# A change to a kernel

A Trainium2 kernel in Tile. Each change is traced through the code before it is run; then its result is given, and at the end why.

## The kernel

This version passes the check below. Parts that the changes do not touch are left out, as marked.

~~~python
import math
from contextlib import ExitStack
from functools import partial
import concourse.bass as bass
import concourse.tile as tile
from concourse import mybir
from concourse.masks import make_identity
from concourse._compat import with_exitstack
F32 = mybir.dt.float32
BF16 = mybir.dt.bfloat16
I32 = mybir.dt.int32
AF = mybir.ActivationFunctionType
ALU = mybir.AluOpType
AX = mybir.AxisListType
PSUM = bass.MemoryType.PSUM
DRAM = bass.MemoryType.DRAM
P = 128
H = 4
D = 32
BAND = 16
EPS = 1e-5
NEG = -1e38
NT = 4
GA = 8
GB = 16
RUN = 32
SAFE = 30.0
LARGE = 1e20
EXP_SET = "natural_log_exp_and_others"
class Consts:
    pass
def load_constants(ctx, tc, x, t_wiT, t_woT, f_wiT, f_woT, w1T, w2T, cols, rows):
    nc = tc.nc
    B, T, FB, C = x.shape
    k = Consts()
    k.NI = w1T.shape[1] // P
    const = ctx.enter_context(tc.tile_pool(name="const", bufs=1))
    k.const = const
    k.cols = const.tile([P, 16], F32, name="cols_sb")
    nc.sync.dma_start(k.cols, cols)
    k.rows = const.tile([P, 3, C], F32, name="rows_sb")
    for i in range(3):
        nc.sync.dma_start(k.rows[:, i, :], rows[i : i + 1, :].partition_broadcast(P).squeeze(1))
    def weight(src, n, name):
        t = const.tile([P, n], F32, name=name)
        nc.scalar.dma_start(t, src)
        return t
# ... lines 48 to 50 left out
    k.w2T = const.tile([P, k.NI, C], F32, name="w2T_sb")
    nc.scalar.dma_start(k.w2T, w2T.rearrange("(j p) c -> p j c", p=P))
    k.ident = const.tile([P, P], F32, name="ident")
    make_identity(nc, k.ident)
    k.mhalf = const.tile([P, NT], F32, name="mhalf")
    nc.vector.memset(k.mhalf, -0.5)
    dram = ctx.enter_context(tc.tile_pool(name="dram", bufs=1, space=DRAM))
    k.x1 = [dram.tile([T, FB, C], F32, name=f"x1_{b}") for b in range(B)]
    return k
def shifted_path(tc, k, x, out):
    nc = tc.nc
    B, T, FB, C = x.shape
    NI = k.NI
    NC_T = T // P
    scale = 1.0 / math.sqrt(D)
    with ExitStack() as ctx:
        gconst = ctx.enter_context(tc.tile_pool(name="gconst", bufs=1))
        xpool = ctx.enter_context(tc.tile_pool(name="gx", bufs=3))
        work = ctx.enter_context(tc.tile_pool(name="gwork", bufs=3))
        small = ctx.enter_context(tc.tile_pool(name="gsmall", bufs=6))
        ps_s = ctx.enter_context(tc.tile_pool(name="gps_s", bufs=2, space=PSUM))
        ps = ctx.enter_context(tc.tile_pool(name="gps", bufs=4, space=PSUM))
        ident_b = gconst.tile([P, P], BF16, name="ident_b")
        nc.vector.tensor_copy(ident_b, k.ident)
        mask_t = gconst.tile([P, 3, P], BF16, name="mask_t")
# ... lines 76 to 81 left out
        mask_f = gconst.tile([P, NT, P], BF16, name="mask_f")
# ... lines 83 to 89 left out
        for i in (2, 7):
            t = gconst.tile([P, 1], F32, name=f"bqs{i}")
            nc.vector.tensor_scalar_mul(t, k.cols[:, i : i + 1], scale)
            bqs.append(t)
        def col(i):
            return k.cols[:, i : i + 1]
        def norm_transposed(src, w_col, b_col):
            stats = small.tile([P, NT, 6], F32, name="stats")
            mv = small.tile([P, NT, 2], F32, name="mv")
# ... lines 99 to 101 left out
            rstd = small.tile([P, NT], F32, name="rstd")
            nc.gpsimd.tensor_scalar(rstd, mv[:, :, 1], EPS, None, ALU.add)
            nc.gpsimd.tensor_tensor(rstd, rstd, k.mhalf, ALU.pow)
            xh = work.tile([P, NT, C], F32, name="xh")
            xp = ps.tile([P, NT * P], F32, name="xp", tag="ps")
# ... lines 107 to 111 left out
            xnT = work.tile([P, NT * P], F32, name="xnT")
            nc.scalar.activation(xnT, xp, AF.Identity, bias=col(b_col), scale=col(w_col))
            return xnT
        def attention(src, dst, which, banks, mask, exp_after):
# ... lines 116 to 118 left out
            qp = ps.tile([P, NT * P], F32, name="qp", tag="ps")
            nc.tensor.matmul(qp, wi[:, 0:C], xnT, start=True, stop=True)
            qT = work.tile([P, NT * P], F32, name="qT")
            nc.scalar.activation(qT, qp, AF.Identity, bias=bqs[which], scale=scale)
            kp = ps.tile([P, NT * P], F32, name="kp", tag="ps")
            nc.tensor.matmul(kp, wi[:, C : 2 * C], xnT, start=True, stop=True)
            kT = work.tile([P, NT * P], F32, name="kT")
            nc.scalar.activation(kT, kp, AF.Identity, bias=col(c0 + 3), scale=1.0)
            vp = ps.tile([P, NT, C], F32, name="vp", tag="ps")
# ... lines 128 to 131 left out
            v = work.tile([P, NT, C], F32, name="v")
            nc.vector.tensor_copy(v, vp)
            pT = {}
            for bi, (rows_, _) in enumerate(banks):
                nb = sum(len(ks) for _, _, ks in rows_)
                nr = len(rows_)
                for hp in range(H // 2):
                    sp = ps_s.tile([P, 2, 512], F32, name="sp")
# ... lines 140 to 153 left out
                    nmax = small.tile([P, 2, nr], F32, name="nmax")
# ... lines 155 to 165 left out
                    p = work.tile([P, 2, nb * P], F32, name="p", tag="p")
                    rsum = small.tile([P, 2, nr], F32, name="rsum")
# ... lines 168 to 192 left out
                    for j in range(2):
                        tp = ps.tile([P, 512], F32, name="tp", tag="ps")
# ... lines 195 to 198 left out
                        t = work.tile([P, nb * P], F32, name="pT", tag="pT", bufs=6)
# ... lines 200 to 204 left out
            op = ps.tile([P, NT * P], F32, name="op", tag="ps")
# ... lines 206 to 215 left out
            oT = work.tile([P, NT * P], F32, name="oT")
            nc.scalar.activation(oT, op, AF.Identity, bias=col(c0 + 4), scale=1.0)
            yp = ps.tile([P, NT, C], F32, name="yp", tag="ps")
# ... lines 219 to 223 left out
        def order_act(ins, after):
            if after is not None:
                tc.add_manual_dep(
                    ins.ins, after.name,
                    mybir.DependencyInfo(mybir.DependencyClass.NoSync, mybir.DependencyReason.DATA),
                    reason="activation tables",
                )
# ... lines 231 to 235 left out
        for b in range(B):
            xv = x[b].rearrange("(o p) f c -> p o f c", p=P)
            x1v = k.x1[b].rearrange("(o p) f c -> p o f c", p=P)
            for f0 in range(0, FB, GA):
                xt = xpool.tile([P, GA, NC_T, C], F32, name="xt", tag="x")
                for o in range(NC_T):
                    nc.sync.dma_start(xt[:, :, o, :], xv[:, o, f0 : f0 + GA, :])
                for g in range(0, GA, seq_per):
                    cur = xt[:, g : g + seq_per].rearrange("p f o c -> p (f o) c")
                    rd = work.tile([P, NT, C], F32, name="rd")
# ... lines 246 to 255 left out
        for b in range(B):
            x1v = k.x1[b].rearrange("t f c -> f t c")
            outv = out[b].rearrange("t f c -> f t c")
            for t0 in range(0, T, GB):
                xt = xpool.tile([P, GB, C], F32, name="xb", tag="x")
                nc.sync.dma_start(xt, x1v[:, t0 : t0 + GB, :])
                x2 = xpool.tile([P, GB, C], F32, name="x2", tag="x2", bufs=2)
# ... lines 263 to 271 left out
                for g in range(0, GB, NT):
                    cur = x2[:, g : g + NT, :]
                    xnT = norm_transposed(lambda i: cur[:, i, :], 10, 11)
                    hT = work.tile([P, NI, NT * P], F32, name="hT", bufs=2)
                    for j in range(NI):
                        hp_ = ps.tile([P, NT * P], F32, name="hp", tag="ps")
# ... lines 278 to 281 left out
                    res = work.tile([P, NT, C], F32, name="res")
# ... lines 283 to 285 left out
                    zp = ps.tile([P, NT, C], F32, name="zp", tag="ps")
# ... lines 287 to 294 left out
def fold(tc, k):
    nc = tc.nc
    const = k.const
    C = P
    scale = 1.0 / math.sqrt(D)
    def col(i):
        return k.cols[:, i : i + 1]
    k.ones = const.tile([P, P], F32, name="ones")
    nc.vector.memset(k.ones, 1.0)
    k.wf, k.wn, k.bq, k.orow = [], [], [], []
    tests = const.tile([P, 6], F32, name="tests")
    with tc.tile_pool(name="foldp", bufs=2) as fp, tc.tile_pool(name="foldps", bufs=1, space=PSUM) as pp:
        for a in range(2):
            c0 = 5 * a
            wi, wo = k.wiT[a], k.woT[a]
            bp = pp.tile([P, 2], F32, name="bp")
            nc.tensor.matmul(bp[:, 0:1], wi[:, 0:C], col(c0 + 1), start=True, stop=True)
            nc.tensor.matmul(bp[:, 1:2], wi[:, 2 * C : 3 * C], col(c0 + 1), start=True, stop=True)
            bq = const.tile([P, 1], F32, name=f"bq{a}")
            nc.vector.tensor_scalar(bq, bp[:, 0:1], col(c0 + 2), scale, ALU.add, ALU.mult)
            bv = fp.tile([P, 1], F32, name="bv")
            nc.vector.tensor_tensor(bv, bp[:, 1:2], col(c0 + 4), ALU.add)
            wf = const.tile([P, 3 * C], F32, name=f"wf{a}")
            nc.vector.tensor_scalar(wf[:, 0:C], wi[:, 0:C], col(c0), scale, ALU.mult, ALU.mult)
            nc.vector.tensor_scalar(wf[:, C : 3 * C], wi[:, C : 3 * C], col(c0), None, ALU.mult)
            wn = const.tile([P, C], F32, name=f"wn{a}")
            nc.vector.tensor_scalar(wn, wo, -1.0, None, ALU.mult)
            bvb = fp.tile([P, P], F32, name="bvb")
            nc.vector.tensor_scalar(bvb, k.ones, bv, None, ALU.mult)
            op = pp.tile([P, C], F32, name="op")
            nc.tensor.matmul(op, bvb, wo, start=True, stop=True)
            orow = const.tile([P, C], F32, name=f"orow{a}")
            nc.vector.tensor_tensor(orow, op, k.rows[:, a, :], ALU.add)
            brp = pp.tile([1, P], F32, name="brp")
            nc.tensor.matmul(brp, bq, k.ident, start=True, stop=True)
            br = fp.tile([1, P], F32, name="br")
            nc.vector.tensor_copy(br, brp)
            gq = pp.tile([P, P], F32, name="gq")
            nc.tensor.matmul(gq, wf[:, 0:C], wf[:, 0:C], start=True, stop=False)
            nc.tensor.matmul(gq, br, br, start=False, stop=True)
            gk = pp.tile([P, P], F32, name="gk")
            nc.tensor.matmul(gk, wf[:, C : 2 * C], wf[:, C : 2 * C], start=True, stop=True)
            gs = fp.tile([P, P], F32, name="gs")
# ... lines 338 to 342 left out
            for j, w in ((1, wf[:, 2 * C : 3 * C]), (2, wo)):
                sq = fp.tile([P, P], F32, name="sq")
# ... lines 345 to 350 left out
        b1p = pp.tile([P, k.NI], F32, name="b1p")
# ... lines 352 to 355 left out
        k.b1 = const.tile([P, k.NI], F32, name="b1")
        nc.vector.tensor_tensor(k.b1, b1p, k.cols[:, 12 : 12 + k.NI], ALU.add)
        k.w1f = const.tile([P, k.NI * P], F32, name="w1f")
        nc.vector.tensor_scalar(k.w1f, k.w1T, col(10), None, ALU.mult)
        tp = pp.tile([P, 6], F32, name="tp")
        nc.tensor.matmul(tp, k.ones, tests, start=True, stop=True)
        ok = fp.tile([P, 6], F32, name="ok")
        for a in range(2):
            nc.vector.tensor_scalar(
                ok[:, 3 * a : 3 * a + 1], tp[:, 3 * a : 3 * a + 1], SAFE * SAFE / (C * (C + 1)), None, ALU.is_le
            )
            nc.vector.tensor_scalar(
                ok[:, 3 * a + 1 : 3 * a + 3], tp[:, 3 * a + 1 : 3 * a + 3], LARGE, None, ALU.is_le
            )
        allok = fp.tile([P, 1], F32, name="allok")
        nc.vector.tensor_reduce(allok, ok, AX.X, ALU.min)
        flag = const.tile([P, 1], I32, name="flag")
        nc.vector.tensor_copy(flag, allok)
    return nc.values_load(flag[0:1, 0:1], min_val=0, max_val=1)
def by_rows(t):
    return t.rearrange("p (t i q) -> p i t q", i=NT, q=D)
def by_tile(t):
    return t.rearrange("p (i t q) -> p i t q", i=NT, q=D)
class Group:
    def __init__(self, path, src, dst, before=None, store=None):
        self.path, self.src, self.dst = path, src, dst
        self.before, self.store = before, store
    def load(self):
        if self.before is not None:
            self.before()
    def bias(self):
        pass
    def statistics(self):
        path, vector = self.path, self.path.vector
        self.mv = path.small.tile([P, NT, 2], F32, name="mv", bufs=16)
        stats = path.small.tile([P, NT, 6], F32, name="stats")
        for i in range(NT):
            vector.bn_stats(stats[:, i, :], self.src()[:, i, :])
        for i in range(NT):
            vector.bn_aggr(self.mv[:, i, :], stats[:, i, :])
    def root(self):
        path, gpsimd = self.path, self.path.gpsimd
        self.rstd = path.small.tile([P, NT], F32, name="rstd", bufs=16)
        gpsimd.tensor_scalar(self.rstd, self.mv[:, :, 1], EPS, None, ALU.add)
        gpsimd.tensor_tensor(self.rstd, self.rstd, path.k.mhalf, ALU.pow)
    def normalize(self):
        path, vector = self.path, self.path.vector
        self.xh = path.work.tile([P, NT, P], F32, name="xh", bufs=2)
        for i in range(NT):
            vector.tensor_scalar(
                self.xh[:, i, :], self.src()[:, i, :], self.mv[:, i, 0:1], self.rstd[:, i : i + 1],
                ALU.subtract, ALU.mult,
            )
    def turn(self):
        path = self.path
        z = path.work.tile([P, H, P], F32, name="z", bufs=2)
        path.vector.transpose(
            z.rearrange("p c (t q) -> p c t q", q=D), self.xh.rearrange("p t (c q) -> p c t q", q=D)
        )
        self.turned = path.dram.tile([H, D, NT, P], F32, name="turned")
        for i in range(NT):
            path.nc.sync.dma_start(self.turned[:, :, i, :].rearrange("c a x -> a c x"), z[rows_of(i)])
    def fetch(self):
        path = self.path
        self.xnT = path.work.tile([P, NT * P], F32, name="xnT")
        path.nc.sync.dma_start(self.xnT, self.turned.rearrange("c a i x -> (c a) (i x)"))
    def first_half(self):
        pass
    def first_function(self):
        pass
    def first_mask(self):
        pass
    def second_half(self):
        pass
    def second_function(self):
        pass
    def second_mask(self):
        pass
    def last_sum(self):
        pass
    def queries_keys(self):
        pass
    def take_query(self):
        pass
    def take_key(self):
        pass
    def values(self):
        pass
    def take_values(self):
        pass
    def weigh(self):
        pass
    def invert(self):
        pass
    def divide(self):
        pass
    def output(self):
        pass
    def finish(self):
        pass
class Attention(Group):
    which = None
    def bias(self):
        self.path.gpsimd.tensor_tensor(
            self.dst(), self.src(), self.path.k.orow[self.which].unsqueeze(1).to_broadcast([P, NT, P]), ALU.add
        )
    def queries_keys(self):
        path = self.path
        wf = path.k.wf[self.which]
        self.qp = path.bank([P, NT * P], "qp")
        product(path, self.qp, wf[:, 0:P], self.xnT)
        self.kp = path.bank([P, NT * P], "kp")
        product(path, self.kp, wf[:, P : 2 * P], self.xnT)
    def take_query(self):
        path = self.path
        self.qT = path.work.tile([P, NT * P], F32, name="qT")
        path.scalar.activation(self.qT, self.qp, AF.Identity, bias=path.k.bq[self.which], scale=1.0)
    def take_key(self):
        path = self.path
        self.kT = path.work.tile([P, NT * P], F32, name="kT")
        path.scalar.copy(self.kT, self.kp)
    def values(self):
        path = self.path
        wv = path.k.wf[self.which][:, 2 * P : 3 * P]
        self.vp = path.bank([P, NT, P], "vp")
        for i in range(NT):
            product(path, self.vp[:, i], self.xnT[:, i * P : (i + 1) * P], wv)
    def take_values(self):
        path = self.path
        self.v = path.work.tile([P, NT, P], F32, name="v")
        path.scalar.copy(self.v, self.vp)
    def invert(self):
        path = self.path
        ln = path.work.tile([P, NT * P], F32, name="ln", bufs=2)
        path.scalar.activation(ln, self.rp, AF.Ln)
        self.r0 = path.work.tile([P, NT * P], F32, name="r0", bufs=2)
        path.scalar.activation(self.r0, ln, AF.Exp, scale=-1.0)
    def invert_exactly(self):
        self.r0 = None
        self.r = self.path.work.tile([P, NT * P], F32, name="ln", bufs=2)
        self.path.vector.reciprocal(self.r, self.rp)
    def divide(self):
        path, vector = self.path, self.path.vector
        if self.r0 is None:
            self.oT = path.work.tile([P, NT * P], F32, name="oT", bufs=2)
            u = path.work.tile([P, NT * P], F32, name="u", bufs=2)
            vector.tensor_tensor(by_rows(u), by_tile(self.op), by_tile(self.r), ALU.mult)
            vector.tensor_scalar(self.oT, u, -1.0, None, ALU.mult)
            return
        t = path.work.tile([P, NT * P], F32, name="t", bufs=2)
        vector.tensor_tensor(by_rows(t), by_tile(self.rp), by_tile(self.r0), ALU.mult)
        u = path.work.tile([P, NT * P], F32, name="u", bufs=2)
        vector.tensor_tensor(by_rows(u), by_tile(self.op), by_tile(self.r0), ALU.mult)
        self.oT = path.work.tile([P, NT * P], F32, name="oT", bufs=2)
        vector.scalar_tensor_tensor(self.oT, t, 2.0, u, ALU.subtract, ALU.mult)
    def output(self):
        path = self.path
        self.yp = path.bank([P, NT, P], "yp")
        for i in range(NT):
            product(path, self.yp[:, i], self.oT[:, i * P : (i + 1) * P], path.k.wn[self.which])
    def finish(self):
        self.path.vector.tensor_tensor(self.dst(), self.yp, self.dst(), ALU.add)
        if self.store is not None:
            self.store()
def rows_of(h):
    return slice(h * D, (h + 1) * D)
def product(path, out, weights, x):
    if not path.by_columns:
        path.tensor.matmul(out, weights, x, start=True, stop=True)
        return
    for c in range(P // D):
        path.tensor.matmul(out[rows_of(c)], weights[:, rows_of(c)], x, start=True, stop=True)
class OverTime(Attention):
    which = 0
    W = 3 * P
    def scores(self, s):
        path = self.path
        W, a = self.W, 2 * s * P
        self.sp = [path.bank([P, W], "sp") for h in range(H)]
        for h in range(H):
            r = rows_of(h)
            path.tensor.matmul(
                self.sp[h][:, 0 : 2 * P], self.kT[r, a : a + P], self.qT[r, a : a + 2 * P], start=True, stop=True
            )
        for h in range(H):
            r = rows_of(h)
            path.tensor.matmul(
                self.sp[h][:, 2 * P : W], self.kT[r, a + P : a + 2 * P], self.qT[r, a + P : a + 2 * P],
                start=True, stop=True,
            )
    def weights(self, s):
        path = self.path
        for h in range(H):
            path.scalar.activation(self.p[:, s, h, 0 : self.W], self.sp[h], AF.Exp)
    def mask(self, s):
        path = self.path
        for n in (2, 0):
            blk = self.block(s, n)
            path.gpsimd.affine_select(
                out=blk, in_=blk, compare_op=ALU.is_ge, fill=path.zero, base=0,
                pattern=[[0, H], [1, P]], channel_multiplier=-1,
            )
    def block(self, s, n):
        return self.p[:, s, :, n * P : (n + 1) * P]
    def add(self, engine, s):
        engine.tensor_tensor(self.block(s, 3), self.block(s, 1), self.block(s, 2), ALU.add)
    def first_half(self):
        self.p = self.path.work.tile([P, 2, H, self.W + P], F32, name="pt", tag="p", bufs=2)
        self.scores(0)
    def first_function(self):
        self.weights(0)
    def first_mask(self):
        self.mask(0)
        self.add(self.path.gpsimd, 0)
    def second_half(self):
        self.scores(1)
    def second_function(self):
        self.weights(1)
    def second_mask(self):
        self.mask(1)
    def last_sum(self):
        self.add(self.path.vector, 1)
    def weigh_one(self, op, s):
        path, p, v, W = self.path, self.p, self.v, self.W
        for h in range(H):
            r = rows_of(h)
            path.tensor.matmul(op[r, s, :], v[:, 2 * s, r], p[:, s, h, 0 : 2 * P], start=True, stop=False)
        for h in range(H):
            r = rows_of(h)
            path.tensor.matmul(
                op[r, s, P : 2 * P], v[:, 2 * s + 1, r], p[:, s, h, 2 * P : W], start=False, stop=True
            )
    def weigh(self):
        path = self.path
        op = path.bank([P, 2, 2 * P], "op")
        rp = path.bank([P, 2, 2 * P], "rp")
        self.weigh_one(op, 0)
        sums = self.p.rearrange("p s h (n q) -> p s h n q", q=P)[:, :, :, 0:4:3, :]
        for h in range(H):
            path.tensor.matmul(rp[rows_of(h), :, :], path.k.ones[:, 0:D], sums[:, :, h], start=True, stop=True)
        self.weigh_one(op, 1)
        self.op = op.rearrange("p s q -> p (s q)")
        self.rp = rp.rearrange("p s q -> p (s q)")
class OverBands(Attention):
    which = 1
    by_vector = 1
    def scores(self, heads):
        path = self.path
        self.sp = {h: path.bank([P, NT * P], "sp") for h in heads}
        for i in range(NT):
            c = slice(i * P, (i + 1) * P)
            for h in heads:
                r = rows_of(h)
                path.tensor.matmul(self.sp[h][:, c], self.kT[r, c], self.qT[r, c], start=True, stop=True)
    def first_function(self):
        for h in range(H):
            self.path.scalar.activation(self.p[:, h].rearrange("p i q -> p (i q)"), self.sp[h], AF.Exp)
    def first_mask(self):
        path = self.path
        for h in range(H - self.by_vector):
            blk = self.p[:, h]
            for s in (1, -1):
                path.gpsimd.affine_select(
                    out=blk, in_=blk, compare_op=ALU.is_ge, fill=path.zero, base=BAND,
                    pattern=[[0, NT], [-s, P]], channel_multiplier=s,
                )
    def second_mask(self):
        path = self.path
        for h in range(H - self.by_vector, H):
            blk = self.p[:, h]
            path.vector.tensor_tensor(blk, blk, path.band.unsqueeze(1).to_broadcast([P, NT, P]), ALU.mult)
    def first_half(self):
        self.p = self.path.work.tile([P, H, NT, P], F32, name="pf", tag="p", bufs=2)
        self.scores(range(H))
    def weigh(self):
        path = self.path
        self.rp = path.bank([P, NT * P], "rp")
        for h in range(H):
            path.tensor.matmul(
                self.rp[rows_of(h), :], path.k.ones[:, 0:D], self.p[:, h].rearrange("p i q -> p (i q)"),
                start=True, stop=True,
            )
        self.op = path.bank([P, NT * P], "op")
        for i in range(NT):
            c = slice(i * P, (i + 1) * P)
            for h in range(H):
                r = rows_of(h)
                path.tensor.matmul(self.op[r, c], self.v[:, i, r], self.p[:, h, i, :], start=True, stop=True)
class FeedForward(Group):
    def bias(self):
        path = self.path
        path.gpsimd.tensor_tensor(
            self.dst(), self.src(), path.k.rows[:, 2:3, :].to_broadcast([P, NT, P]), ALU.add
        )
    def hidden(self, js):
        path = self.path
        for j in js:
            self.hp[j] = path.bank([P, NT * P], "hp")
            path.tensor.matmul(self.hp[j], path.k.w1f[:, j * P : (j + 1) * P], self.xnT, start=True, stop=True)
    def gelus(self, js):
        path = self.path
        for j in js:
            path.scalar.activation(
                by_rows(self.hT[:, j, :]), by_tile(self.hp[j]), AF.Gelu,
                bias=path.k.b1[:, j : j + 1], scale=1.0,
            )
    def first_half(self):
        self.hp = {}
        self.hT = self.path.work.tile([P, self.path.k.NI, NT * P], F32, name="hT")
        self.hidden((0, 1))
    def first_function(self):
        self.gelus((0, 1))
    def second_half(self):
        self.hidden((2, 3))
    def second_function(self):
        self.gelus((2, 3))
    def weigh(self):
        path, NI = self.path, self.path.k.NI
        self.zp = path.bank([P, NT, P], "zp")
        for i in range(NT):
            for j in range(NI):
                path.tensor.matmul(
                    self.zp[:, i], self.hT[:, j, i * P : (i + 1) * P], path.k.w2T[:, j, :],
                    start=(j == 0), stop=(j == NI - 1),
                )
    def divide(self):
        self.path.vector.tensor_tensor(self.dst(), self.zp, self.dst(), ALU.add)
        self.store()
class InOrder:
    def __init__(self, tc, engine):
        self.tc, self.engine = tc, engine
    def __getattr__(self, name):
        emit = getattr(self.engine, name)
        def pinned(*args, **kwargs):
            return self.tc.keep_in_program_order(emit(*args, **kwargs))
        return pinned
class BoundedPath:
    def __init__(self, ctx, tc, k):
        self.tc, self.nc, self.k = tc, tc.nc, k
        self.xpool = ctx.enter_context(tc.tile_pool(name="xpool", bufs=3))
        self.work = ctx.enter_context(tc.tile_pool(name="work", bufs=3))
        self.small = ctx.enter_context(tc.tile_pool(name="small", bufs=6))
        self.ps = ctx.enter_context(tc.tile_pool(name="ps", bufs=8, space=PSUM))
        self.tensor, self.vector = InOrder(tc, tc.nc.tensor), InOrder(tc, tc.nc.vector)
        self.scalar, self.gpsimd = InOrder(tc, tc.nc.scalar), InOrder(tc, tc.nc.gpsimd)
        self.dram = ctx.enter_context(tc.tile_pool(name="turns", bufs=3, space=DRAM))
        self.zero = 0.0
        once = ctx.enter_context(tc.tile_pool(name="once", bufs=1))
        self.band = once.tile([P, P], F32, name="band")
        tc.nc.gpsimd.memset(self.band, 1.0)
        for s in (1, -1):
            tc.nc.gpsimd.affine_select(
                out=self.band, in_=self.band, compare_op=ALU.is_ge, fill=0.0, base=BAND,
                pattern=[[-s, P]], channel_multiplier=s,
            )
    def bank(self, shape, name):
        return self.ps.tile(shape, F32, name=name, tag="ps")
    @staticmethod
    def of_times(ap, i, f):
        o = ap.shape[0] // P
        return ap.rearrange("(o t q) f c -> o q t f c", o=o, q=D)[i % o][:, :, f]
    @staticmethod
    def of_bands(ap, a, n):
        return ap[a : a + n].rearrange("t (m q) c -> q (t m) c", q=D)
    def quad(self, held, name, bufs):
        held[name] = self.xpool.tile([P, NT, NT, P], F32, name=name, tag=name, bufs=bufs)
    def groups(self, x, out):
        nc, k = self.nc, self.k
        B, T, FB, C = x.shape
        NC_T = T // P
        for b in range(B):
            for f0 in range(0, FB, GA):
                held = {}
                def load(g, f0=f0, b=b, held=held):
                    if g == 0:
                        self.quad(held, "x", 4)
                    for i in range(2 * g, min(2 * g + 2, NT)):
                        f = f0 + i // NC_T * NT
                        nc.sync.dma_start(held["x"][rows_of(i)], self.of_times(x[b], i, slice(f, f + NT)))
                def store(g, f0=f0, b=b, held=held):
                    for i in range(NT if g % 2 else 0):
                        f = f0 + i // NC_T * NT + g
                        nc.sync.dma_start(
                            self.of_times(k.x1[b], i, slice(f - 1, f + 1)), held["res"][rows_of(i), :, g - 1 : g + 1]
                        )
                def part(name, g, held=held):
                    if name == "res" and name not in held:
                        self.quad(held, "res", 2)
                    return held[name][:, :, g]
                for g in range(NT):
                    yield OverTime(self, partial(part, "x", g), partial(part, "res", g), partial(load, g), partial(store, g))
        for b in range(B):
            for r0 in range(0, T, RUN):
                run = []
                for t0 in range(r0, r0 + RUN, GB):
                    held = {}
                    def load(g, t0=t0, b=b, held=held):
                        if g == 0:
                            self.quad(held, "x", 4)
                            self.quad(held, "x2", 2 * RUN // GB)
                        for i in range(2 * g, min(2 * g + 2, NT)):
                            nc.sync.dma_start(
                                held["x"][rows_of(i)].rearrange("q g t c -> q (g t) c"),
                                self.of_bands(k.x1[b], t0 + NT * i, NT),
                            )
                    def store(g, t0=t0, b=b, held=held):
                        for i in range(NT if g % 2 else 0):
                            nc.sync.dma_start(
                                self.of_bands(out[b], t0 + NT * i + g - 1, 2),
                                held["res"][rows_of(i), g - 1 : g + 1].rearrange("q g t c -> q (g t) c"),
                            )
                    def part(name, g, held=held):
                        if name == "res" and name not in held:
                            self.quad(held, "res", 2)
                        return held[name][:, g]
                    run += [(g, part, load, store) for g in range(NT)]
                for g, part, load, _ in run:
                    yield OverBands(self, partial(part, "x", g), partial(part, "x2", g), partial(load, g))
                for g, part, _, store in run:
                    yield FeedForward(self, partial(part, "x2", g), partial(part, "res", g), None, partial(store, g))
    def run(self, x, out):
        groups = list(self.groups(x, out))
        def do(n, *names):
            if 0 <= n < len(groups):
                for name in names:
                    getattr(groups[n], name)()
        def at(n, kind):
            return 0 <= n < len(groups) and isinstance(groups[n], kind)
        def do_at(n, kind, *names):
            if at(n, kind):
                do(n, *names)
        A = RUN // NT
        self.scalar.preload_act_table_set(EXP_SET)
        for n in range(-11, len(groups) + 2):
            feeds = [at(n - 2 + i, FeedForward) for i in range(5)]
            bands = [at(n - 2 + i, OverBands) for i in range(5)]
            turn = feeds[2] and bands[1]
            self.by_columns = at(n - 1, Attention)
            do(n + 11, "load")
            do_at(n + 4, OverTime, "statistics")
            if bands[2] and feeds[1]:
                self.scalar.preload_act_table_set(EXP_SET)
            do_at(n + 4, FeedForward, "root")
            do(n, "first_half", "first_function", "first_mask")
            if turn:
                do(n, "second_half", "second_function")
            do_at(n + 2, Attention, "fetch")
            do_at(n + 1, FeedForward, "fetch")
            do_at(n + 2, FeedForward, "normalize", "turn")
            do_at(n + 3, Attention, "normalize", "turn")
            do_at(n + 4, OverTime, "root")
            if bands[2]:
                do(n, "second_mask")
            do(n - 1, "weigh")
            do(n - 1, "invert_exactly" if turn else "invert")
            if bands[2] or turn:
                do(n - 2, "output", "finish")
            do(n - 1, "divide")
            do_at(n + 5, FeedForward, "statistics")
            if not turn:
                do(n, "second_half", "second_function")
            if not bands[2]:
                do(n, "second_mask", "bias")
                do_at(n + A, OverBands, "bias")
                if at(n - 1, FeedForward) and at(n - 2, OverBands):
                    do_at(n + A - 1, OverBands, "statistics", "root")
                if not turn:
                    do_at(n + A, OverBands, "statistics", "root")
            do(n + 1, "queries_keys", "take_query", "take_key")
            if not bands[2] and not turn:
                do(n - 2, "output", "finish")
            do(n + 1, "values", "take_values")
            do(n, "last_sum")
def bounded_path(tc, k, x, out):
    with ExitStack() as ctx:
        BoundedPath(ctx, tc, k).run(x, out)
@with_exitstack
def conv_seq_kernel(
    ctx: ExitStack,
    tc: tile.TileContext,
    x: bass.AP,
# ... lines 837 to 845 left out
):
    k = load_constants(ctx, tc, x, t_wiT, t_woT, f_wiT, f_woT, w1T, w2T, cols, rows)
    bounded = fold(tc, k)
    with tc.If(bounded > 0) as cmp:
# ... lines 850 to 852 left out
def kernel(**inputs):
# ... lines 854 to 857 left out
    C = a["x"].shape[-1]
    columns = []
    for k in ("t", "f"):
        columns += [a[f"ln_{k}_w"], a[f"ln_{k}_b"], *a[f"{k}_bi"].reshape(3, C)]
    columns += [a["ln_n_w"], a["ln_n_b"], *a["b1"].reshape(-1, C)]
    arrays = {
        "x": a["x"],
# ... lines 865 to 873 left out
    arrays = {f"in_{k}": np.ascontiguousarray(v) for k, v in arrays.items()}
    nc = bacc.Bacc("TRN2", target_bir_lowering=False, num_devices=1)
    args = [
        nc.dram_tensor(k, v.shape, mybir.dt.from_np(v.dtype), kind="ExternalInput").ap()
        for k, v in arrays.items()
    ]
    args.append(nc.dram_tensor("out", a["x"].shape, F32, kind="ExternalOutput").ap())
    with tile.TileContext(nc, schedule_with_timeline_sim=True) as tc:
        conv_seq_kernel(tc, *args)
    r = run_bass_kernel_spmd(nc, [arrays], core_ids=[0])
    return r.results[0]["out"]
~~~

## The check

Each version is built for the chip and then run in the instruction-level simulator with its race detector on. The run must end, and the outputs must be finite and agree with the reference within bounds. A version can fail by a data race, a semaphore race, a deadlock, NaN or inf, wrong values, a read of memory that it has not written, or a refusal by the build. The simulator fills memory that was never written with NaN and refuses most reads of bytes that still belong to an earlier tile. Tile gives a tile its slot at its first write; tiles of one tag take their slots in the order in which the code first writes them, while other ready work may be reordered; a deadlock over slots is found when the kernel is built. The race detector takes semaphore waits and drains, with what follows from them, as order. Queue order serves between TensorE's matmuls and transposes, except in the row-tile case below; on another engine it does not order a compute instruction's write after an earlier compute instruction's read, whatever the distance. It also counts as data races, when nothing orders them, two engines on one PSUM bank and 32-partition quadrant, reads included; two matmuls from different row tiles of one tiling mode into one bank and quadrant; and two Pool instructions in which different Q7 cores both read or both write the same 16 partitions, the cores being counted from each operand's start partition. A wait on an engine's compute instruction covers its earlier compute instructions. Most reads of SBUF or PSUM bytes last written under another tensor's name are refused, padding included.

## Change 1, to the kernel above

~~~diff
--- before.py
+++ after.py
@@ -431,8 +431,6 @@
         pass
     def second_mask(self):
         pass
-    def last_sum(self):
-        pass
     def queries_keys(self):
         pass
     def take_query(self):
@@ -482,7 +480,7 @@
             product(path, self.vp[:, i], self.xnT[:, i * P : (i + 1) * P], wv)
     def take_values(self):
         path = self.path
-        self.v = path.work.tile([P, NT, P], F32, name="v")
+        self.v = path.work.tile([P, NT, P], F32, name="v", bufs=4)
         path.scalar.copy(self.v, self.vp)
     def invert(self):
         path = self.path
@@ -527,75 +525,89 @@
         path.tensor.matmul(out[rows_of(c)], weights[:, rows_of(c)], x, start=True, stop=True)
 class OverTime(Attention):
     which = 0
-    W = 3 * P
-    def scores(self, s):
-        path = self.path
-        W, a = self.W, 2 * s * P
-        self.sp = [path.bank([P, W], "sp") for h in range(H)]
-        for h in range(H):
-            r = rows_of(h)
-            path.tensor.matmul(
-                self.sp[h][:, 0 : 2 * P], self.kT[r, a : a + P], self.qT[r, a : a + 2 * P], start=True, stop=True
+    early, late = (1, 2), (0, 3)
+    def root(self):
+        path, vector = self.path, self.path.vector
+        var = self.mv[:, :, 1]
+        ln = path.small.tile([P, NT], F32, name="lnv")
+        path.scalar.activation(ln, var, AF.Ln, bias=path.eps)
+        y = path.small.tile([P, NT], F32, name="y")
+        path.scalar.activation(y, ln, AF.Exp, scale=-0.5)
+        t = path.small.tile([P, NT], F32, name="vy")
+        vector.scalar_tensor_tensor(t, var, EPS, y, ALU.add, ALU.mult)
+        vector.scalar_tensor_tensor(t, t, -0.5, y, ALU.mult, ALU.mult)
+        self.rstd = path.small.tile([P, NT], F32, name="rstd", bufs=16)
+        vector.scalar_tensor_tensor(self.rstd, t, 1.5, y, ALU.add, ALU.mult)
+    def first_tiles(self):
+        path = self.path
+        self.p0 = path.work.tile([P, 2, H, 2 * P], F32, name="p0", tag="p", bufs=3)
+        self.s0 = {h: path.bank([P, 2, 2 * P], "sp") for h in self.early + self.late}
+    def second_tiles(self):
+        path = self.path
+        self.p1 = path.work.tile([P, 2, H, 2, P], F32, name="p1", tag="h", bufs=2)
+        self.s1 = [path.bank([P, 2, 2, P], "sp") for _ in range(2)]
+    def first_scores(self, h, s):
+        r, a = rows_of(h), 2 * s * P
+        self.path.tensor.matmul(
+            self.s0[h][:, s], self.kT[r, a : a + P], self.qT[r, a : a + 2 * P], start=True, stop=True
+        )
+    def second_scores(self, h, s):
+        r, a = rows_of(h), (2 * s + 1) * P
+        self.path.tensor.matmul(
+            self.s1[h // 2][:, h % 2, s], self.kT[r, a : a + P], self.qT[r, a : a + P], start=True, stop=True
+        )
+    def first_weights(self, heads):
+        for h in heads:
+            self.path.scalar.activation(self.p0[:, :, h], self.s0[h], AF.Exp)
+    def second_weights(self):
+        for i in range(2):
+            self.path.scalar.activation(
+                self.p1[:, :, 2 * i : 2 * i + 2, 0].rearrange("p s h q -> p h s q"), self.s1[i], AF.Exp
             )
-        for h in range(H):
-            r = rows_of(h)
-            path.tensor.matmul(
-                self.sp[h][:, 2 * P : W], self.kT[r, a + P : a + 2 * P], self.qT[r, a + P : a + 2 * P],
-                start=True, stop=True,
-            )
-    def weights(self, s):
-        path = self.path
-        for h in range(H):
-            path.scalar.activation(self.p[:, s, h, 0 : self.W], self.sp[h], AF.Exp)
-    def mask(self, s):
-        path = self.path
-        for n in (2, 0):
-            blk = self.block(s, n)
-            path.gpsimd.affine_select(
-                out=blk, in_=blk, compare_op=ALU.is_ge, fill=path.zero, base=0,
-                pattern=[[0, H], [1, P]], channel_multiplier=-1,
-            )
-    def block(self, s, n):
-        return self.p[:, s, :, n * P : (n + 1) * P]
+    def mask(self, blk):
+        path = self.path
+        path.gpsimd.affine_select(
+            out=blk, in_=blk, compare_op=ALU.is_ge, fill=path.zero, base=0,
+            pattern=[[0, 2], [0, H], [1, P]], channel_multiplier=-1,
+        )
+    def mask_first(self):
+        self.mask(self.p0[:, :, :, 0:P])
+    def mask_second(self):
+        self.mask(self.p1[:, :, :, 0])
     def add(self, engine, s):
-        engine.tensor_tensor(self.block(s, 3), self.block(s, 1), self.block(s, 2), ALU.add)
-    def first_half(self):
-        self.p = self.path.work.tile([P, 2, H, self.W + P], F32, name="pt", tag="p", bufs=2)
-        self.scores(0)
-    def first_function(self):
-        self.weights(0)
-    def first_mask(self):
-        self.mask(0)
-        self.add(self.path.gpsimd, 0)
-    def second_half(self):
-        self.scores(1)
-    def second_function(self):
-        self.weights(1)
-    def second_mask(self):
-        self.mask(1)
-    def last_sum(self):
-        self.add(self.path.vector, 1)
-    def weigh_one(self, op, s):
-        path, p, v, W = self.path, self.p, self.v, self.W
-        for h in range(H):
-            r = rows_of(h)
-            path.tensor.matmul(op[r, s, :], v[:, 2 * s, r], p[:, s, h, 0 : 2 * P], start=True, stop=False)
-        for h in range(H):
-            r = rows_of(h)
-            path.tensor.matmul(
-                op[r, s, P : 2 * P], v[:, 2 * s + 1, r], p[:, s, h, 2 * P : W], start=False, stop=True
-            )
+        engine.tensor_tensor(self.p1[:, s, :, 1], self.p1[:, s, :, 0], self.p0[:, s, :, P : 2 * P], ALU.add)
     def weigh(self):
-        path = self.path
+        path, v = self.path, self.v
+        rp = path.bank([P, 2, 2, P], "rp")
+        for n in range(2):
+            for h in range(H):
+                w = self.p1[:, :, h, 1] if n else self.p0[:, :, h, 0:P]
+                path.tensor.matmul(rp[rows_of(h), :, n], path.k.ones[:, 0:D], w, start=True, stop=True)
         op = path.bank([P, 2, 2 * P], "op")
-        rp = path.bank([P, 2, 2 * P], "rp")
-        self.weigh_one(op, 0)
-        sums = self.p.rearrange("p s h (n q) -> p s h n q", q=P)[:, :, :, 0:4:3, :]
-        for h in range(H):
-            path.tensor.matmul(rp[rows_of(h), :, :], path.k.ones[:, 0:D], sums[:, :, h], start=True, stop=True)
-        self.weigh_one(op, 1)
+        for s in range(2):
+            for h in range(H):
+                r = rows_of(h)
+                path.tensor.matmul(op[r, s, :], v[:, 2 * s, r], self.p0[:, s, h], start=True, stop=False)
+            for h in range(H):
+                r = rows_of(h)
+                path.tensor.matmul(
+                    op[r, s, P : 2 * P], v[:, 2 * s + 1, r], self.p1[:, s, h, 0], start=False, stop=True
+                )
         self.op = op.rearrange("p s q -> p (s q)")
-        self.rp = rp.rearrange("p s q -> p (s q)")
+        self.rp = rp.rearrange("p s n q -> p (s n q)")
+def time_scores(old, new):
+    if new is not None:
+        new.first_tiles()
+    if old is not None:
+        old.second_tiles()
+    for h, second, s in (
+        (0, 1, 0), (1, 0, 0), (2, 0, 0), (3, 1, 0), (0, 1, 1), (3, 1, 1), (0, 0, 0), (3, 0, 0),
+        (1, 0, 1), (2, 0, 1), (0, 0, 1), (3, 0, 1), (1, 1, 0), (2, 1, 0), (1, 1, 1), (2, 1, 1),
+    ):
+        if second and old is not None:
+            old.second_scores(h, s)
+        if not second and new is not None:
+            new.first_scores(h, s)
 class OverBands(Attention):
     which = 1
     by_vector = 1
@@ -625,7 +637,7 @@
             blk = self.p[:, h]
             path.vector.tensor_tensor(blk, blk, path.band.unsqueeze(1).to_broadcast([P, NT, P]), ALU.mult)
     def first_half(self):
-        self.p = self.path.work.tile([P, H, NT, P], F32, name="pf", tag="p", bufs=2)
+        self.p = self.path.work.tile([P, H, NT, P], F32, name="pf", tag="p", bufs=3)
         self.scores(range(H))
     def weigh(self):
         path = self.path
@@ -661,7 +673,7 @@
             )
     def first_half(self):
         self.hp = {}
-        self.hT = self.path.work.tile([P, self.path.k.NI, NT * P], F32, name="hT")
+        self.hT = self.path.work.tile([P, self.path.k.NI, NT * P], F32, name="hT", tag="h", bufs=2)
         self.hidden((0, 1))
     def first_function(self):
         self.gelus((0, 1))
@@ -701,6 +713,8 @@
         self.dram = ctx.enter_context(tc.tile_pool(name="turns", bufs=3, space=DRAM))
         self.zero = 0.0
         once = ctx.enter_context(tc.tile_pool(name="once", bufs=1))
+        self.eps = once.tile([P, 1], F32, name="eps")
+        tc.nc.vector.memset(self.eps, EPS)
         self.band = once.tile([P, P], F32, name="band")
         tc.nc.gpsimd.memset(self.band, 1.0)
         for s in (1, -1):
@@ -790,24 +804,39 @@
             feeds = [at(n - 2 + i, FeedForward) for i in range(5)]
             bands = [at(n - 2 + i, OverBands) for i in range(5)]
             turn = feeds[2] and bands[1]
+            old, new = (groups[i] if at(i, OverTime) else None for i in (n, n + 1))
             self.by_columns = at(n - 1, Attention)
             do(n + 11, "load")
-            do_at(n + 4, OverTime, "statistics")
             if bands[2] and feeds[1]:
                 self.scalar.preload_act_table_set(EXP_SET)
             do_at(n + 4, FeedForward, "root")
+            do_at(n + 4, OverTime, "root")
             do(n, "first_half", "first_function", "first_mask")
+            time_scores(old, new)
+            if new is not None:
+                new.first_weights(new.early)
+            if old is not None:
+                old.second_weights()
+                old.mask_second()
             if turn:
                 do(n, "second_half", "second_function")
-            do_at(n + 2, Attention, "fetch")
+            do_at(n + 3, OverTime, "fetch")
+            do_at(n + 2, OverBands, "fetch")
             do_at(n + 1, FeedForward, "fetch")
             do_at(n + 2, FeedForward, "normalize", "turn")
-            do_at(n + 3, Attention, "normalize", "turn")
-            do_at(n + 4, OverTime, "root")
+            do_at(n + 3, OverBands, "normalize", "turn")
+            do_at(n + 4, OverTime, "normalize", "turn")
+            do_at(n + 5, OverTime, "statistics")
             if bands[2]:
                 do(n, "second_mask")
             do(n - 1, "weigh")
             do(n - 1, "invert_exactly" if turn else "invert")
+            if new is not None:
+                new.first_weights(new.late)
+                new.mask_first()
+            if old is not None:
+                old.add(self.gpsimd, 0)
+                old.add(self.vector, 1)
             if bands[2] or turn:
                 do(n - 2, "output", "finish")
             do(n - 1, "divide")
@@ -821,11 +850,12 @@
                     do_at(n + A - 1, OverBands, "statistics", "root")
                 if not turn:
                     do_at(n + A, OverBands, "statistics", "root")
-            do(n + 1, "queries_keys", "take_query", "take_key")
+            do_at(n + 2, OverTime, "queries_keys", "take_query", "take_key")
+            do_at(n + 1, OverBands, "queries_keys", "take_query", "take_key")
             if not bands[2] and not turn:
                 do(n - 2, "output", "finish")
-            do(n + 1, "values", "take_values")
-            do(n, "last_sum")
+            do_at(n + 2, OverTime, "values", "take_values")
+            do_at(n + 1, OverBands, "values", "take_values")
 def bounded_path(tc, k, x, out):
     with ExitStack() as ctx:
         BoundedPath(ctx, tc, k).run(x, out)
~~~

### Trace

1. Hunks in order.
- `last_sum` stub removed.
- `v`: `bufs=4`.
- `OverTime` rewritten: own `root` (tags `lnv`, `y`, `vy`, `rstd`); `p0` (tag `p`, 3 slots); `p1` (tag `h`, 2 slots); PSUM tiles `s0[0..3]` of `[P,2,256]` and `s1[0..1]` of `[P,2,2,128]`, one 2 KiB bank each; new `mask`, `add`, `weigh`; `time_scores` interleaves 16 matmuls.
- `pf`: tag `p`, 3 slots.
- `hT`: tag `h`, 2 slots.
- `eps` tile `[P,1]`, memset.
- `run`: `old, new` = groups n, n+1; the OverTime statistics, normalize, turn, fetch, queries, values and first scores move one trip earlier.

2. Do row tiles share a bank? `first_scores(h, s)` reads `kT[r]`, `qT[r]` at partition 32h, so it is row tile h, with output on all 128 partitions. It writes `s0[h]`: one bank per row tile. `second_scores` writes `self.s1[h // 2][:, h % 2, s]`: `s1[0]` takes row tiles 0 and 1, `s1[1]` takes row tiles 2 and 3, all quadrants. The previous code gave each `h` its own `sp[h]`. The Trainium skill, "PSUM — Partial Sum Buffer", states that different row tiles cannot access one bank at the same time and that software must synchronise them. The check counts such a pair as a race unless a wait or drain orders it, and queue order does not serve across row tiles. The question is whether a wait falls between the pairs.

3. The sequence in `time_scores`, with banks named A=`s1[0]`, B=`s1[1]`, Sh=`s0[h]`:
m1 A row0; m2 S1; m3 S2; m4 B row3; m5 A row0; m6 B row3; m7 S0; m8 S3; m9 S1; m10 S2; m11 S0; m12 S3; m13 A row1; m14 B row2; m15 A row1; m16 B row2.
Pairs at risk: (m1, m5) against (m13, m15) in A, and (m4, m6) against (m14, m16) in B. To order them, TensorE must wait, before m13 and m14, on something that follows the completion of m5 and m6.

4. What waits lie between m6 and m13? m7 and m8 are first writes of S0 and S3 and may wait for a slot. Slot release follows the previous holder's readers, from the earlier trip. Operands `qT`, `kT` of both groups were written by ScalarE in earlier trips (`queries_keys` at n+2). In ScalarE's pinned order, what comes first after `time_scores` is `first_weights(early)`, which reads S1 and S2 and so needs m9 and m10, then `second_weights`, which needs m15 and m16.

5. Bank count at this point: first writes go A, S1, S2, B, S0, S3, six of 8 slots. The previous trip ended by allocating `qp`, `kp`, `yp`, `vp`. Their readers (`take_query`, `take_key`, `finish`, `take_values`) depend only on matmuls ahead of m1. Any slot wait at m7 or m8 therefore points to instructions that do not follow m5 or m6. m13 to m16 need no new slot. The `kT` of `old` was already waited for at m1. No printed line of this path adds a drain, a manual wait or a cross-engine round trip between m6 and m13. `InOrder` pins program order only.

6. Does queue order chain through another tile? m5 (row 0) to m7 and m11 (row 0) is queue order within one row tile. m13 is row 1, and queue order does not serve between it and the row 0 writes m1 and m5 in A. m14 is row 2, and queue order does not serve between it and the row 3 writes m4 and m6 in B. No wait joins row 0 to row 1 or row 3 to row 2. The order of the list spaces the writes by about eight instructions, which gives distance and not a wait. m5 writes columns 128:256 of A and m13 writes 256:384. The byte ranges are disjoint, yet the bank and quadrants are the same. First occurrence is n=0, `old = groups[0]`. On the last OverTime trip `new` is None, leaving m1, m4, m5, m6, m13, m14, m15, m16, with m13 two places behind m5. The pair is unordered on every schedule: a bank conflict of the kind the check names.

7. A failure before the race is still possible, so the index line comes next. `groups[i] if at(i, OverTime)` is guarded by `0 <= n < len(groups)`, so negative n yields None. `do(n, "first_half", ...)` on OverTime now lands on `Group` stubs. `last_sum` has no remaining caller.

8. Stage order for OverTime group g: load at trip g-11, statistics g-5, root then normalize and turn g-4, fetch g-3, queries and values g-2, first scores and first mask g-1, second scores, second mask and adds g, weigh g+1, output g+2. Each producer comes before its consumer. `eps` is memset in `__init__` before use as bias. `x` quads: loaded from trip g-11 and last read by `bias` at trip g, as before.

9. SBUF slots. `v`: written at the end of trip g-2, read at trip g+1. At the write of v(g), v(g-1) and v(g-2) are live, and v(g-3) was read earlier in that trip, so 4 slots suffice. `qT`, `kT`: written at g-2, last read at the start of g, 2 to 3 live of 3. `p0`: written at g-1, read at g+1. `first_weights(early)` of trip n precedes `weigh(n-1)`, so p0(n-1), p0(n), p0(n+1) are live: 3 of 3. `p1`: written at g, read at g+1; p1(n) and p1(n-1) are live, 2 of 2. `hT` is written at trip n and read at n+1, also 2 of 2.

10. PSUM slots. After `time_scores`, S1, S2, A, B are freed by ScalarE. S0 and S3 wait for `first_weights(late)`, which sits behind `invert`, which needs `rp`. `rp` and `op` need two slots while S0 and S3 hold two, and six are free or freeing. No cycle forms.

11. Space. Tag `p`: before 2 × 16 KiB (2·4·512·4 B); now 3 × 8 KiB. With NI = 4, `hT` before 3 × 8 KiB; tag `h` now 2 × 8 KiB. `v` grows by 2 KiB. Net change is −8 − 8 + 2 = −14 KiB.

12. Values. `p0[:, s, h]` holds keys of block 2s against queries 2s and 2s+1; the first 128 columns are masked causally. `p1[...,0]` is the diagonal of block 2s+1, masked. `add` writes `p1[:, s, :, 1]` before `weigh` reads it. `rp[rows, :, n]` forms `(s n q)`, matching `op`'s `(s q)`. Each `rp` matmul has `start=True` and does not accumulate. `op` finishes s=0 accumulation before s=1 starts, so the clear of the written-bits harms nothing. These matmuls use all 128 input partitions and column tiles only. `root` is one Newton step: y·(1.5 − 0.5·(var+EPS)·y²), correct, with Ln and Exp in `EXP_SET`. The mask pattern `[[0,2],[0,H],[1,P]]` matches the three free dims of `blk`. GpSimd touches SBUF only, and each operand starts at partition 0.

13. Lines of `conv_seq_kernel`, `fold` and `load_constants` are left out and are not relied on.

14. Weighing. Slots, space and values close at steps 8 to 12. The open item is step 6: row tiles 0 and 1 write `s1[0]`, and row tiles 3 and 2 write `s1[1]`, on all four quadrants, with no printed wait between them. The fault does not depend on the schedule and is met at trip n=0. The forecast is a data race on a PSUM bank.

Verdict before the run: it fails with a data race (chance of passing: 30 in 100).

### Result

The version failed with a data race.

~~~text
PsumBankConflict: PSUM bank conflict (core 0): PE WRITE(sp_455) and the earlier PE WRITE(sp_455) both use PSUM bank 6, partitions 0-31, and nothing orders them: the earlier instruction is PE instruction #44 and engine PE is only synchronized with PE instructions through #35. PSUM collision: two Tensor Engine matmuls from different row tiles (stationary operands at SBUF partitions 0 and 32, tiling mode 32x128) write the same PSUM bank quadrant (partitions 0-127 and 0-127) without ordering. The PE array runs different row tiles of one tiling mode concurrently; on trn2 this is NRT error 1004 (PSUM_COLLISION) at 4 or more fp32 columns per matmul and silently wrong sums at 1-2 columns.
Prior Instruction I-461 :  PE Matmult out=[dt.float32@sp_455_set+128:[[512, 128], [1, 128]]] in=[dt.float32@qT_363_set+384:[[512, 32], [1, 128]], dt.float32@kT_365_set+384:[[512, 32], [1, 128]]] start_tensor_calc=True stop_tensor_calc=True tile_size=(32, 128) tile_position=(0, 0) 
Current Instruction I-469 :  PE Matmult out=[dt.float32@sp_455_set+256:[[512, 128], [1, 128]]] in=[dt.float32@qT_363_set+16512:[[512, 32], [1, 128]], dt.float32@kT_365_set+16512:[[512, 32], [1, 128]]] start_tensor_calc=True stop_tensor_calc=True tile_size=(32, 128) tile_position=(32, 0) 
~~~

## Trying a fix

Step 6 names the pair: I-461 is m5 (`sp_455_set+128`, stationary at partition 0), I-469 is m13 (`+256`, partition 32), both in bank 6. PE is synchronized only through #35, short of #44. Each head needs its own bank, which also mends `s1[1]`.

~~~diff
--- before.py
+++ after.py
@@ -546,5 +546,5 @@
         path = self.path
         self.p1 = path.work.tile([P, 2, H, 2, P], F32, name="p1", tag="h", bufs=2)
-        self.s1 = [path.bank([P, 2, 2, P], "sp") for _ in range(2)]
+        self.s1 = [path.bank([P, 2, P], "sp") for h in range(H)]
     def first_scores(self, h, s):
         r, a = rows_of(h), 2 * s * P
@@ -555,5 +555,5 @@
         r, a = rows_of(h), (2 * s + 1) * P
         self.path.tensor.matmul(
-            self.s1[h // 2][:, h % 2, s], self.kT[r, a : a + P], self.qT[r, a : a + P], start=True, stop=True
+            self.s1[h][:, s], self.kT[r, a : a + P], self.qT[r, a : a + P], start=True, stop=True
         )
     def first_weights(self, heads):
@@ -561,8 +561,6 @@
             self.path.scalar.activation(self.p0[:, :, h], self.s0[h], AF.Exp)
     def second_weights(self):
-        for i in range(2):
-            self.path.scalar.activation(
-                self.p1[:, :, 2 * i : 2 * i + 2, 0].rearrange("p s h q -> p h s q"), self.s1[i], AF.Exp
-            )
+        for h in range(H):
+            self.path.scalar.activation(self.p1[:, :, h, 0], self.s1[h], AF.Exp)
     def mask(self, blk):
         path = self.path
~~~

Every score bank now has one row tile, so queue order serves within it, and a reused bank waits for its last reader. The risk is slots: `s0` and `s1` take all 8. Everything allocated on the previous trip has its readers ahead in program order, and the early and second exponentials free six banks before `rp` and `op` need two. SBUF is unchanged. A later fault, hidden so far by this early stop, remains possible. Chance of passing: 83 in 100.

The patched version passed the check.

The pass confirms that one bank per head cures the race and that eight score tiles fit the PSUM slots without deadlock; the patched version was not run on a chip. `s1[1]` was mended in the same patch, but no run tested it alone. The patch gives up the paired heads: `second_weights` now issues four exponentials instead of two, and each `s1` tile fills half a bank. No wait is written by hand, but the two added tiles take two more slots, and a first write into a reused slot waits for that slot's earlier readers.

## Why change 1 failed

The rule is in the message and in the Trainium skill, "PSUM — Partial Sum Buffer": different row tiles of one tiling mode may not write one bank and quadrant at once, and software must order them. Before the change each head had its own `self.sp[h]`.

A chip would be exposed too (not run). That page reports error 1004 at 4 or more fp32 columns, and these write 128. Whether this spaced pair overlaps in time is not settled.

The trace in hindsight. Step 6 decided it and holds: it named the pair and the lack of a wait between the row tiles.

The message settles the doubt of steps 4 and 5: no wait covers m5. The failing run also shows that the build found no slot cycle or space fault (steps 9 to 11), and the patched version shows the same with two more score banks. The pair in `s1[1]` (rows 3 and 2) was not reported; it rests on the code. Trip n=0 is likely but not named by the message. No shape is printed, but NI = 4 in step 11 agrees with `hidden((0, 1))` and `hidden((2, 3))`. Its net of −14 KiB leaves out the new small tiles `lnv`, `y`, `vy` and `eps`, which take back less than 1 KiB.

To carry over. When a change packs several matmul outputs into one PSUM bank, check whether the matmuls are in different row tiles, with operands that start at different multiples of 32 partitions, and write a common quadrant. If they do, and are of one tiling mode, each row tile needs its own bank, or a wait or an explicit drain must order them, because spacing in the TensorE queue does not order row tiles.
